# A change to a kernel

A Trainium2 kernel in Tile for eight cores. Each change is traced through the code before it is run; then its result is given, and at the end why.

## The reference

~~~python
import numpy as np
import jax
import jax.numpy as jnp
def _softmax(x, axis=-1):
    return jax.nn.softmax(x, axis=axis)
def _gelu(x):
    return jax.nn.gelu(x, approximate=True)
def _silu(x):
    return jax.nn.silu(x)
def _sigmoid(x):
    return jax.nn.sigmoid(x)
def _layernorm(x, axis=-1, eps=1e-05):
    m = jnp.mean(x, axis=axis, keepdims=True)
    v = jnp.var(x, axis=axis, keepdims=True)
    return (x - m) / jnp.sqrt(v + eps)
def _scatter_add(tgt, idx, src, axis=0):
    return tgt.at[idx].add(src)
def _segment_sum(src, seg, n):
    return jax.ops.segment_sum(src, seg, n)
kernel_name = 'mk_flamingo_gated_d1_seqx_r4_a04bdc'
def setup_float32(seed: int=0):
    np.random.seed(seed)
    _w = jnp.asarray
    def _rec_inputs():
        import jax
        import jax.numpy as jnp
        _rk = jax.random.key(0)
        x = -0.0002928 + 1 * jax.random.normal(jax.random.fold_in(_rk, 1), (16, 512, 256), jnp.float32)
        _lenS = 512 - jax.random.randint(jax.random.fold_in(_rk, 7), (16,), 0, max(1, 512 // 4) + 1, jnp.int32)
        _lenS2 = 1601 - jax.random.randint(jax.random.fold_in(_rk, 8), (16,), 0, max(1, 1601 // 4) + 1, jnp.int32)
        _ctx_1024P = jax.random.normal(jax.random.fold_in(_rk, 11), (16, 16, 256), jnp.float32)
        _ctx_1024c = jax.random.dirichlet(jax.random.fold_in(_rk, 511), 0.3 * jnp.ones((16,), jnp.float32), (16, 1601))
        _ctx_1024t = jnp.einsum('bsk,bkd->bsd', _ctx_1024c, _ctx_1024P)
        _ctx_1024t = _ctx_1024t * jax.lax.rsqrt(jnp.mean(jnp.square(_ctx_1024t)) + 1e-12) * 0.953939
        ctx_1024 = -0.000292821 + 1.00034 * (_ctx_1024t + 0.3 * jax.random.normal(jax.random.fold_in(_rk, 611), (16, 1601, 256), jnp.float32))
        _g = jax.random.normal(jax.random.fold_in(_rk, 9001), (2, 1), jnp.float32)
        _g = jnp.sign(_g) * jnp.maximum(jnp.abs(_g), 1.0) + (_g == 0) * 1.0
        g_xattn = _g[0]
        g_ffn = _g[1]
        return (x, ctx_1024, g_xattn, g_ffn)
    x, ctx_1024, g_xattn, g_ffn = _rec_inputs()
    def _L0_xattn_setup():
        import jax, jax.numpy as jnp
        import numpy as np
        HIDDEN = 256
        HEADS = 16
        HEAD_DIM = HIDDEN // HEADS
        SCALE = 1.0 / np.sqrt(HEAD_DIM).astype(np.float32)
        key = jax.random.key(0)
        ks = jax.random.split(key, 8)
        b, t = (2, 512)
        x = jax.random.normal(ks[0], (b, t, HIDDEN), dtype=jnp.float32)
        context = x
        s = 0.02
        Wq = jax.random.normal(ks[1], (HIDDEN, HIDDEN), dtype=jnp.float32) * s
        Wk = jax.random.normal(ks[2], (HIDDEN, HIDDEN), dtype=jnp.float32) * s
        Wv = jax.random.normal(ks[3], (HIDDEN, HIDDEN), dtype=jnp.float32) * s
        Wo = jax.random.normal(ks[4], (HIDDEN, HIDDEN), dtype=jnp.float32) * s
        bo = jnp.zeros((HIDDEN,), dtype=jnp.float32)
        return {'x': x, 'context': context, 'Wq': Wq, 'Wk': Wk, 'Wv': Wv, 'Wo': Wo, 'bo': bo}
    _L0_xattn_all = _L0_xattn_setup()
    _L0_xattn_in = {k: v for k, v in _L0_xattn_all.items() if k in ('Wq', 'Wk', 'Wv', 'Wo', 'bo')}
    del _L0_xattn_all
    def _L0_ffn_setup():
        import jax, jax.numpy as jnp
        import numpy as np
        CAPACITY = 2
        B, S, D, E, I = (4, 1024, 256, 8, 1024)
        key = jax.random.key(0)
        k0, k1, k2, k3, k4 = jax.random.split(key, 5)
        x = jax.random.normal(k0, (B, S, D), dtype=jnp.float32)
        gate_w = jax.random.normal(k1, (E, D), dtype=jnp.float32) * 0.006
        w_gate = jax.random.normal(k2, (E, I, D), dtype=jnp.float32) * (1.0 / np.sqrt(D))
        w_up = jax.random.normal(k3, (E, I, D), dtype=jnp.float32) * (1.0 / np.sqrt(D))
        w_down = jax.random.normal(k4, (E, D, I), dtype=jnp.float32) * (1.0 / np.sqrt(I))
        return {'x': x, 'gate_w': gate_w, 'w_gate': w_gate, 'w_up': w_up, 'w_down': w_down}
    _L0_ffn_all = _L0_ffn_setup()
    _L0_ffn_in = {k: v for k, v in _L0_ffn_all.items() if k in ('gate_w', 'w_gate', 'w_up', 'w_down')}
    del _L0_ffn_all
    return {'x': x, 'ctx_1024': ctx_1024, 'g_xattn': g_xattn, 'g_ffn': g_ffn, 'L0_xattn_Wq': _L0_xattn_in['Wq'], 'L0_xattn_Wk': _L0_xattn_in['Wk'], 'L0_xattn_Wv': _L0_xattn_in['Wv'], 'L0_xattn_Wo': _L0_xattn_in['Wo'], 'L0_xattn_bo': _L0_xattn_in['bo'], 'L0_ffn_gate_w': _L0_ffn_in['gate_w'], 'L0_ffn_w_gate': _L0_ffn_in['w_gate'], 'L0_ffn_w_up': _L0_ffn_in['w_up'], 'L0_ffn_w_down': _L0_ffn_in['w_down']}
def reference_float32(x, ctx_1024, g_xattn, g_ffn, L0_xattn_Wq, L0_xattn_Wk, L0_xattn_Wv, L0_xattn_Wo, L0_xattn_bo, L0_ffn_gate_w, L0_ffn_w_gate, L0_ffn_w_up, L0_ffn_w_down):
    import jax
    import jax.numpy as jnp
    def _L0_xattn_ref(x, context, Wq, Wk, Wv, Wo, bo):
        import jax, jax.numpy as jnp
        import numpy as np
        HIDDEN = 256
        HEADS = 16
        HEAD_DIM = HIDDEN // HEADS
        SCALE = 1.0 / np.sqrt(HEAD_DIM).astype(np.float32)
        b, t, c = x.shape
        kv_t = context.shape[1]
        q = x @ Wq.T
        k = context @ Wk.T
        v = context @ Wv.T
        q = q.reshape(b, t, HEADS, HEAD_DIM).transpose(0, 2, 1, 3)
        k = k.reshape(b, kv_t, HEADS, HEAD_DIM).transpose(0, 2, 1, 3)
        v = v.reshape(b, kv_t, HEADS, HEAD_DIM).transpose(0, 2, 1, 3)
        scores = jnp.einsum('bhqd,bhkd->bhqk', q, k) * SCALE
        causal = jnp.tril(jnp.ones((t, kv_t), dtype=bool))
        scores = jnp.where(causal[None, None, :, :], scores, -jnp.inf)
        probs = jax.nn.softmax(scores, axis=-1)
        y = jnp.einsum('bhqk,bhkd->bhqd', probs, v)
        y = y.transpose(0, 2, 1, 3).reshape(b, t, c)
        return y @ Wo.T + bo
    def _L0_ffn_ref(x, gate_w, w_gate, w_up, w_down):
        import jax, jax.numpy as jnp
        import numpy as np
        CAPACITY = 2
        B, S, D = x.shape
        E = gate_w.shape[0]
        k = S // E * CAPACITY
        logits = jnp.einsum('bsd,ed->bse', x, gate_w)
        affinity = jax.nn.softmax(logits, axis=-1)
        affinity = jnp.transpose(affinity, (0, 2, 1))
        gating, idx = jax.lax.top_k(affinity, k)
        bidx = jnp.arange(B)[:, None, None]
        x_in = x[bidx, idx]
        h = jax.nn.silu(jnp.einsum('bekd,eid->beki', x_in, w_gate)) * jnp.einsum('bekd,eid->beki', x_in, w_up)
        x_e = jnp.einsum('beki,edi->bekd', h, w_down)
        out = jnp.zeros_like(x).at[bidx, idx].add(gating[..., None] * x_e)
        return out
    x = x + jnp.tanh(g_xattn[0]) * _L0_xattn_ref(_layernorm(x, axis=-1), ctx_1024, L0_xattn_Wq, L0_xattn_Wk, L0_xattn_Wv, L0_xattn_Wo, L0_xattn_bo)
    x = x + jnp.tanh(g_ffn[0]) * _L0_ffn_ref(_layernorm(x, axis=-1), L0_ffn_gate_w, L0_ffn_w_gate, L0_ffn_w_up, L0_ffn_w_down)
    return x
_drawn_inputs = setup_float32
def setup_float32(seed=0):
    import zlib
    import numpy as np
    out = dict(_drawn_inputs(seed))
    spreads = {'L0_xattn_bo': (0.0, 0.1)}
    factors = {'L0_xattn_Wq': 8.0, 'L0_xattn_Wk': 8.0}
    for name, (base, spread) in spreads.items():
        noise = np.random.default_rng([zlib.crc32(name.encode()), seed]).standard_normal(out[name].shape)
        drawn = base * np.exp(spread * noise) if base else spread * noise
        out[name] = jnp.asarray(drawn.astype(out[name].dtype))
    for name, factor in factors.items():
        out[name] = (out[name] * factor).astype(out[name].dtype)
    return out
def setup_inputs():
    return {k: jnp.asarray(v).astype(jnp.bfloat16) for k, v in setup_float32(0).items()}
def reference(**inputs):
    out = reference_float32(**{k: v.astype(jnp.float32) for k, v in inputs.items()})
    return jax.tree.map(lambda v: v.astype(jnp.bfloat16), out)
~~~

## The kernel

This version passes the check below.

~~~python
from contextlib import ExitStack
from concourse import bass, mybir
BF = mybir.dt.bfloat16
F32 = mybir.dt.float32
I32 = mybir.dt.int32
OP = mybir.AluOpType
AF = mybir.ActivationFunctionType
AX = mybir.AxisListType
MESH = ("core_a", "core_b", "hbm")
NB = 2
NSUB = 32
SHIFT = 60.0
def input_shard_spec():
    e = (MESH, None, None)
    return {
        "x": e,
        "ctx_1024": e,
        "L0_ffn_w_gate": e,
        "L0_ffn_w_up": e,
        "L0_ffn_w_down": e,
    }
class K:
    pass
def setup(tc, ins, k):
    nc = tc.nc
    V, A, G, PE = nc.vector, nc.scalar, nc.gpsimd, nc.tensor
    c = k.const
    k.ones = c.tile([128, 128], BF, name="ones")
    G.memset(k.ones[:], 1.0)
    k.ident = c.tile([128, 128], BF, name="ident")
    G.affine_select(k.ident[:], k.ones[:], pattern=[[-1, 128]], compare_op=OP.is_equal, fill=0.0, base=0, channel_multiplier=1)
    warm = c.tile([128, 1], F32, name="warm")
    A.activation(warm[:], k.ones[:, 0:1], AF.Exp)
    k.x = [k.m2.tile([128, 4, 256], BF, name=f"x{b}", tag="m2") for b in range(NB)]
    k.ctx = [k.m2.tile([128, 4, 256], BF, name=f"ctx{b}", tag="m2") for b in range(NB)]
    k.nat = {w: k.m2.tile([128, 2, 256], BF, name=f"nat{w}", tag="m2") for w in ("Wq", "Wk", "Wv", "Wo")}
    gg = k.gg = c.tile([128, 2], BF, name="gg")
    natgw = k.natgw = c.tile([8, 256], BF, name="natgw")
    bo = k.bo = c.tile([1, 256], BF, name="bo")
    natg = k.natg = k.w4.tile([128, 8, 256], BF, name="natg", tag="w4")
    natu = k.natu = k.w4.tile([128, 8, 256], BF, name="natu", tag="w4")
    natd = k.natd = k.w4.tile([128, 2, 1024], BF, name="natd", tag="w4")
    def rows(a):
        return a.rearrange("(t p) d -> p t d", p=128)
    nc.sync.dma_start(out=k.x[0][:, 0:2], in_=rows(ins["x"][0])[:, 0:2])
    nc.scalar.dma_start(out=k.nat["Wq"][:], in_=rows(ins["L0_xattn_Wq"][:]))
    nc.sync.dma_start(out=k.x[0][:, 2:4], in_=rows(ins["x"][0])[:, 2:4])
    nc.scalar.dma_start(out=k.nat["Wk"][:], in_=rows(ins["L0_xattn_Wk"][:]))
    nc.sync.dma_start(out=k.ctx[0][:], in_=rows(ins["ctx_1024"][0, 0:512, :]))
    nc.scalar.dma_start(out=k.nat["Wv"][:], in_=rows(ins["L0_xattn_Wv"][:]))
    nc.sync.dma_start(out=gg[:, 0:1], in_=ins["g_xattn"][:].partition_broadcast(128))
    nc.sync.dma_start(out=gg[:, 1:2], in_=ins["g_ffn"][:].partition_broadcast(128))
    nc.sync.dma_start(out=natg[:], in_=rows(ins["L0_ffn_w_gate"][0]))
    nc.sync.dma_start(out=natu[:], in_=rows(ins["L0_ffn_w_up"][0]))
    nc.sync.dma_start(out=natd[:], in_=ins["L0_ffn_w_down"][0].rearrange("(t p) i -> p t i", p=128))
    nc.sync.dma_start(out=k.nat["Wo"][:], in_=rows(ins["L0_xattn_Wo"][:]))
    nc.sync.dma_start(out=bo[:], in_=ins["L0_xattn_bo"][:].unsqueeze(0))
    nc.sync.dma_start(out=natgw[:], in_=ins["L0_ffn_gate_w"][:])
    nc.sync.dma_start(out=k.x[1][:], in_=rows(ins["x"][1]))
    nc.sync.dma_start(out=k.ctx[1][:], in_=rows(ins["ctx_1024"][1, 0:512, :]))
    k.wT = {}
    for w in ("Wq", "Wk"):
        k.wT[w] = k.sb.tile([128, 2, 512], BF, name=f"T{w}")
        G.memset(k.wT[w][:].rearrange("p a (h z) -> p a h z", z=32)[:, :, :, 16:32], 0.0)
    k.mhalf = c.tile([128, 4], F32, name="mhalf")
    G.memset(k.mhalf[:], -0.5)
    pi = c.tile([128, 1], I32, name="pi")
    G.iota(pi[:], pattern=[[0, 1]], base=0, channel_multiplier=1)
    pg = c.tile([128, 4], I32, name="pg")
    V.tensor_scalar(pg[:, 0:1], pi[:], 31, None, op0=OP.bitwise_and)
    V.tensor_scalar(pg[:, 1:2], pi[:], 15, None, op0=OP.bitwise_and)
    V.tensor_scalar(pg[:, 2:3], pi[:], 4, None, op0=OP.logical_shift_right)
    V.tensor_scalar(pg[:, 3:4], pi[:], 5, None, op0=OP.logical_shift_right)
    pf = k.pf = c.tile([128, 4], F32, name="pf")
    V.tensor_copy(pf[:], pg[:])
    k.ksel = c.tile([128, 1], F32, name="ksel")
    V.tensor_scalar(k.ksel[:], pf[:, 0:1], 16.0, None, op0=OP.is_equal)
    k.jblk = c.tile([128, 4], BF, name="jblk")
    for j in range(4):
        V.tensor_scalar(k.jblk[:, j : j + 1], pf[:, 3:4], float(j), None, op0=OP.is_equal)
    k.smask = c.tile([128, NSUB], BF, name="smask")
    G.memset(k.smask[:], 0.0)
    G.affine_select(k.smask[:], k.smask[:], pattern=[[-1, NSUB]], compare_op=OP.is_ge, fill=-30000.0, base=0, channel_multiplier=1)
    k.mp = [c.tile([128, 4, 4, 32], BF, name=f"mp{i}") for i in range(2)]
    for i in range(2):
        G.memset(k.mp[i][:], 0.0)
    k.vaug = [k.sb.tile([128, 4, 16, 17], BF, name=f"vaug{b}") for b in range(NB)]
    for b in range(NB):
        G.memset(k.vaug[b][:, :, :, 16:17], 1.0)
    k.ri = [k.sb.tile([128, 4, 4, 4], F32, name=f"ri{b}") for b in range(NB)]
def setup_late(tc, k):
    nc = tc.nc
    V, G = nc.vector, nc.gpsimd
    c = k.const
    k.tri = c.tile([128, 128], BF, name="tri")
    G.affine_select(k.tri[:], k.ones[:], pattern=[[1, 128]], compare_op=OP.is_gt, fill=0.0, base=0, channel_multiplier=-1)
    k.identf = c.tile([128, 128], F32, name="identf")
    G.tensor_copy(k.identf[:], k.ident[:])
    k.iotar = c.tile([128, 128], BF, name="iotar")
    G.iota(k.iotar[:], pattern=[[1, 128]], base=0, channel_multiplier=0, allow_small_or_imprecise_dtypes=True)
    pi = c.tile([128, 1], I32, name="pi2")
    G.iota(pi[:], pattern=[[0, 1]], base=0, channel_multiplier=1)
    k.iotap = c.tile([128, 1], F32, name="iotap")
    G.tensor_copy(k.iotap[:], pi[:])
    k.ebase = c.tile([128, 32], F32, name="ebase")
    G.memset(k.ebase[:], 2.718281828459045)
    er = c.tile([128, 8], F32, name="er")
    G.iota(er[:], pattern=[[1, 8]], base=0, channel_multiplier=0, allow_small_or_imprecise_dtypes=True)
    sel = c.tile([128, 8], F32, name="sel")
    V.tensor_scalar(sel[:], er[:], k.pf[:, 2:3], None, op0=OP.is_equal)
    jn = c.tile([128, 1], F32, name="jn")
    V.tensor_scalar(jn[:], k.pf[:, 1:2], 0.0, None, op0=OP.is_gt)
    k.selj = c.tile([128, 8], BF, name="selj")
    V.tensor_scalar(k.selj[:], sel[:], jn[:, 0:1], None, op0=OP.mult)
    k.bd = c.tile([128, 8, 16], BF, name="bd")
    V.tensor_copy(k.bd[:], k.selj[:].unsqueeze(2).broadcast_to([128, 8, 16]))
    k.jw = c.tile([128, 6], F32, name="jw")
    for r in range(6):
        V.tensor_scalar(k.jw[:, r : r + 1], k.pf[:, 1:2], float(1 << (20 - 4 * r)), None, op0=OP.mult)
def weights(tc, k, which):
    nc = tc.nc
    for w in which:
        ps = k.mm.tile([128, 2, 256], BF, name="wps", tag="mm")
        for ti in range(2):
            for to in range(2):
                nc.tensor.transpose(ps[:, ti, to * 128 : to * 128 + 128], k.nat[w][:, to, ti * 128 : ti * 128 + 128], k.ident[:])
        if w in ("Wq", "Wk"):
            tv = k.wT[w][:].rearrange("p a (h z) -> p a h z", z=32)
            nc.scalar.copy(tv[:, :, :, 0:16], ps[:].rearrange("p a (h d) -> p a h d", d=16))
        else:
            t = k.wT[w] = k.sb.tile([128, 2, 256], BF, name=f"T{w}")
            if w == "Wo":
                nc.vector.tensor_scalar(t[:], ps[:], k.tg[:, 0:1], None, op0=OP.mult)
            else:
                nc.vector.tensor_copy(t[:], ps[:])
def expert_weights(tc, k):
    nc = tc.nc
    k.evg = k.big.tile([128, 8, 2, 1024], BF, name="evg")
    k.evu = k.big.tile([128, 8, 2, 1024], BF, name="evu")
    k.evd = k.big.tile([128, 8, 8, 256], BF, name="evd")
    mine = []
    for n, nat in enumerate((k.natg, k.natu, k.natd)):
        m = k.w4.tile([128, 2048], BF, name=f"mine{n}", tag="w4")
        for half in range(2):
            ps = k.mm.tile([128, 1024], BF, name="eps", tag="mm")
            for j in range(8):
                if n < 2:
                    src = nat[:, j, half * 128 : half * 128 + 128]
                else:
                    ic, dc = half * 4 + j // 2, j % 2
                    src = nat[:, dc, ic * 128 : ic * 128 + 128]
                nc.tensor.transpose(ps[:, j * 128 : j * 128 + 128], src, k.ident[:])
            nc.vector.tensor_copy(m[:, half * 1024 : half * 1024 + 1024], ps[:])
        mine.append(m)
    groups = [list(range(8))]
    dsts = (k.evg, k.evu, k.evd)
    flat = [d[:].rearrange("p e a b -> p e (a b)") for d in dsts]
    with tc.collective(replica_groups=groups, shared_outs=flat, sems=3) as cc:
        incs = []
        for n in range(3):
            incs.append(cc.remote_dma_broadcast_einops(flat[n], mine[n][:], remote_sem=cc.sems[n], repeat="R p f -> S p R f"))
        for n in range(3):
            cc.wait_inc(cc.sems[n], incs[n], acquire=[flat[n]])
def layernorm(tc, k, src, dst):
    nc = tc.nc
    V, G = nc.vector, nc.gpsimd
    st = k.small.tile([128, 4, 6], F32, name="st")
    mv = k.small.tile([128, 4, 2], F32, name="mv")
    for t in range(4):
        V.bn_stats(st[:, t, :], src[:, t, :])
        V.bn_aggr(mv[:, t, :], st[:, t, :])
    ve = k.small.tile([128, 4], F32, name="ve")
    V.tensor_scalar(ve[:], mv[:, :, 1], 1e-5, None, op0=OP.add)
    rs = k.small.tile([128, 4], F32, name="rs")
    G.tensor_tensor(rs[:], ve[:], k.mhalf[:], op=OP.pow)
    for t in range(4):
        V.tensor_scalar(dst[:, t, :], src[:, t, :], mv[:, t, 0:1], rs[:, t : t + 1], op0=OP.subtract, op1=OP.mult)
def transpose_tokens(tc, k, src, dst, copy):
    nc = tc.nc
    ps = k.mm.tile([128, 2, 512], BF, name="tps", tag="mm")
    for t in range(4):
        for dc in range(2):
            nc.tensor.transpose(ps[:, dc, t * 128 : t * 128 + 128], src[:, t, dc * 128 : dc * 128 + 128], k.ident[:])
    for dc in range(2):
        copy(dst[:, dc], ps[:, dc])
def project(tc, k, b, s):
    nc = tc.nc
    V, A, PE = nc.vector, nc.scalar, nc.tensor
    first = b == 0
    copy = A.copy if first else V.tensor_copy
    xh = k.m2.tile([128, 4, 256], BF, name="xh", tag="m2")
    layernorm(tc, k, k.x[b], xh)
    xT = k.m2.tile([128, 2, 512], BF, name="xT", tag="m2")
    cT = k.m2.tile([128, 2, 512], BF, name="cT", tag="m2")
    transpose_tokens(tc, k, k.ctx[b], cT, copy)
    transpose_tokens(tc, k, xh, xT, copy)
    s.cT = cT
    s.q = k.w4.tile([128, 4, 512], BF, name="q", tag="w4")
    s.kT = k.w4.tile([128, 4, 512], BF, name="kT", tag="w4")
    s.kb = k.m2.tile([128, 4, 4, NSUB], BF, name="kb", tag="m2")
    for g in range(4):
        ps = k.mm.tile([128, 512], F32, name="qps", tag="mm")
        for dc in range(2):
            PE.matmul(ps[:], k.wT["Wk"][:, dc, g * 128 : g * 128 + 128], cT[:, dc, :], start=dc == 0, stop=dc == 1)
        V.tensor_scalar(s.kT[:, g, :], ps[:], k.ksel[:, 0:1], None, op0=OP.add)
        V.tensor_tensor(
            s.kb[:, g],
            s.kT[:, g, 0:NSUB].unsqueeze(1).broadcast_to([128, 4, NSUB]),
            k.jblk[:].unsqueeze(2).broadcast_to([128, 4, NSUB]),
            op=OP.mult,
        )
        ps = k.mm.tile([128, 512], F32, name="qps", tag="mm")
        for dc in range(2):
            PE.matmul(ps[:], k.wT["Wq"][:, dc, g * 128 : g * 128 + 128], xT[:, dc, :], start=dc == 0, stop=dc == 1)
        if first:
            A.mul(s.q[:, g, :], ps[:], 0.25)
        else:
            V.tensor_scalar(s.q[:, g, :], ps[:], 0.25, None, op0=OP.mult)
def project_v(tc, k, b, s):
    nc = tc.nc
    V, PE = nc.vector, nc.tensor
    s.v = k.vaug[b]
    cT = s.cT
    for kp in range(2):
        ps = k.mm.tile([128, 2, 256], F32, name="vps", tag="mm")
        for k2 in range(2):
            kt = kp * 2 + k2
            for dc in range(2):
                PE.matmul(ps[:, k2, :], cT[:, dc, kt * 128 : kt * 128 + 128], k.wT["Wv"][:, dc, :], start=dc == 0, stop=dc == 1)
        V.tensor_copy(s.v[:, kp * 2 : kp * 2 + 2, :, 0:16], ps[:].rearrange("p a (h d) -> p a h d", d=16))
def stand_in(tc, k, b, s, g):
    nc = tc.nc
    V, PE = nc.vector, nc.tensor
    ps = k.mm.tile([128, 4, 4, NSUB], F32, name="mps", tag="mm")
    for qt in range(4):
        PE.matmul(ps[:, qt], s.q[:, g, qt * 128 : qt * 128 + 128], s.kb[:, g], start=True, stop=qt > 0)
        if qt == 0:
            PE.matmul(ps[:, 0], k.ident[:], k.smask[:].unsqueeze(1).broadcast_to([128, 4, NSUB]), start=False, stop=True)
    mrow = k.small.tile([128, 4, 4], F32, name="mrow")
    V.tensor_reduce(mrow[:], ps[:], axis=AX.X, op=OP.max)
    return mrow
def lower(tc, k, s, g, mrow, shift):
    nc = tc.nc
    V, PE = nc.vector, nc.tensor
    mp = k.mp[g % 2]
    V.tensor_scalar(mp[:, :, :, 16], mrow[:], -1.0, -shift, op0=OP.mult, op1=OP.add)
    mt = k.mm.tile([128, 512], BF, name="mt", tag="mm")
    for qt in range(4):
        PE.transpose(mt[:, qt * 128 : qt * 128 + 128], mp[:, qt].rearrange("p j z -> p (j z)"), k.ident[:])
    V.tensor_tensor(s.q[:, g, :], s.q[:, g, :], mt[:], op=OP.add)
def attention(tc, k, b, s):
    nc = tc.nc
    V, A, G, PE = nc.vector, nc.scalar, nc.gpsimd, nc.tensor
    s.y = k.m2.tile([128, 4, 256], BF, name="y", tag="m2")
    for g in range(4):
        lower(tc, k, s, g, stand_in(tc, k, b, s, g), SHIFT)
        if g == 0:
            project_v(tc, k, b, s)
        heads(tc, k, b, s, g)
def heads(tc, k, b, s, g):
    nc = tc.nc
    V, A, G, PE = nc.vector, nc.scalar, nc.gpsimd, nc.tensor
    y4 = s.y[:].rearrange("p t (g j d) -> p t g j d", g=4, j=4)
    pts = []
    for jp in range(2):
        for kts in ((0,), (1,), (2, 3)):
            ps = k.sc.tile([128, 2, 512], F32, name="scps", tag="sc")
            n = sum(512 - 128 * kt for kt in kts)
            pt = k.m2.tile([128, 2, n], BF, name="pt", tag="m2")
            o = 0
            for kt in kts:
                w = 512 - 128 * kt
                for u in range(2):
                    r = 32 * (2 * jp + u)
                    PE.matmul(
                        ps[:, u, o : o + w],
                        s.kT[r : r + 32, g, kt * 128 : kt * 128 + 128],
                        s.q[r : r + 32, g, kt * 128 : 512],
                        start=True,
                        stop=True,
                    )
                pts.append((pt, o))
                o += w
            A.activation(pt[:], ps[:, :, 0:n], AF.Exp)
            for kt in kts:
                _, o = pts[4 * jp + kt]
                d = pt[:, :, o : o + 128]
                G.affine_select(d, d, pattern=[[0, 2], [1, 128]], compare_op=OP.is_ge, fill=0.0, base=0, channel_multiplier=-1)
    yp = k.mm.tile([128, 4, 4, 17], F32, name="yps", tag="mm")
    for jp in range(2):
        for u in range(2):
            j = 2 * jp + u
            for qt in range(4):
                for kt in range(qt + 1):
                    pt, o = pts[4 * jp + kt]
                    o += (qt - kt) * 128
                    PE.matmul(yp[:, qt, j, :], pt[:, u, o : o + 128], s.v[:, kt, 4 * g + j, :], start=kt == 0, stop=kt == qt)
    ri = k.ri[b][:, g]
    V.reciprocal(ri, yp[:, :, :, 16])
    V.tensor_tensor(y4[:, :, g], yp[:, :, :, 0:16], ri.unsqueeze(3).broadcast_to([128, 4, 4, 16]), op=OP.mult)
def residual(tc, k, b, s):
    nc = tc.nc
    V, PE = nc.vector, nc.tensor
    yT = k.m2.tile([128, 2, 512], BF, name="yT", tag="m2")
    transpose_tokens(tc, k, s.y, yT, V.tensor_copy)
    for t in range(4):
        ps = k.mm.tile([128, 256], F32, name="ops", tag="mm")
        PE.matmul(ps[:], k.ones[0:1, :], k.bog[:], start=True, stop=False)
        for dc in range(2):
            PE.matmul(ps[:], yT[:, dc, t * 128 : t * 128 + 128], k.wT["Wo"][:, dc, :], start=False, stop=dc == 1)
        V.tensor_tensor(k.x1[b][:, t, :], k.x[b][:, t, :], ps[:], op=OP.add)
def route(tc, k, b, s):
    nc = tc.nc
    V, A, G, PE = nc.vector, nc.scalar, nc.gpsimd, nc.tensor
    sm = k.small
    s.x2 = k.sb.tile([128, 4, 256], BF, name=f"x2{b}")
    layernorm(tc, k, k.x1[b], s.x2)
    xT = k.m2.tile([128, 2, 512], BF, name="x2T", tag="m2")
    transpose_tokens(tc, k, s.x2, xT, V.tensor_copy)
    lg = k.mm.tile([128, 4, 8], F32, name="lg", tag="mm")
    for t in range(4):
        for dc in range(2):
            PE.matmul(lg[:, t, :], xT[:, dc, t * 128 : t * 128 + 128], k.gwT[:, dc, :], start=dc == 0, stop=dc == 1)
    mx = sm.tile([128, 4], F32, name="mx")
    V.tensor_reduce(mx[:], lg[:], axis=AX.X, op=OP.max)
    ex = sm.tile([128, 4, 8], F32, name="ex")
    V.tensor_tensor(ex[:], lg[:], mx[:].unsqueeze(2).broadcast_to([128, 4, 8]), op=OP.subtract)
    G.tensor_tensor(ex[:], k.ebase[:].rearrange("p (t e) -> p t e", t=4), ex[:], op=OP.pow)
    su = sm.tile([128, 4], F32, name="su")
    V.tensor_reduce(su[:], ex[:], axis=AX.X, op=OP.add)
    rr = sm.tile([128, 4], F32, name="rr")
    V.reciprocal(rr[:], su[:])
    aff = sm.tile([128, 4, 8], F32, name="aff")
    V.tensor_tensor(aff[:], ex[:], rr[:].unsqueeze(2).broadcast_to([128, 4, 8]), op=OP.mult)
    s.affb = sm.tile([128, 4, 8], BF, name="affb")
    V.tensor_scalar(s.affb[:], aff[:], k.tg[:, 1:2], None, op0=OP.mult)
    ki = sm.tile([128, 4, 8], I32, name="ki")
    V.tensor_scalar(ki[:], aff[:].bitcast(I32), 6, None, op0=OP.logical_shift_right)
    key = sm.tile([128, 4, 8], F32, name="key")
    V.tensor_copy(key[:], ki[:])
    kps = k.mm.tile([128, 512], F32, name="kps", tag="mm")
    krep = sm.tile([128, 4, 8, 16], F32, name="krep", bufs=1)
    V.tensor_copy(krep[:], key[:].unsqueeze(3).broadcast_to([128, 4, 8, 16]))
    for t in range(4):
        PE.transpose(kps[:, t * 128 : t * 128 + 128], krep[:, t].rearrange("p e j -> p (e j)"), k.identf[:])
    keyT = sm.tile([128, 512], F32, name="keyT", bufs=1)
    V.tensor_copy(keyT[:], kps[:])
    lop = k.mm.tile([128, 1], F32, name="lop", tag="mm")
    cand = k.jw[:, 0:1]
    fa = sm.tile([128, 6], BF, name="fa")
    for r in range(6):
        junk = sm.tile([128, 512], BF, name="junk", bufs=1)
        cnt = sm.tile([128, 1], F32, name="cnt")
        V.tensor_scalar(junk[:], keyT[:], cand, None, op0=OP.is_ge, op1=OP.add, accum_out=cnt[:])
        V.tensor_scalar(fa[:, r : r + 1], cnt[:], 128.0, float(1 << (20 - 4 * r)), op0=OP.is_ge, op1=OP.mult)
        if r < 5:
            PE.matmul(lop[:], k.bd[:].rearrange("p e j -> p (e j)"), fa[:, r : r + 1], start=r == 0, stop=r == 4, skip_group_check=True)
            cd = sm.tile([128, 1], F32, name="cd")
            V.tensor_tensor(cd[:], lop[:], k.jw[:, r + 1 : r + 2], op=OP.add)
            cand = cd[:]
    fs = sm.tile([128, 6, 8], BF, name="fs")
    V.tensor_tensor(fs[:], k.selj[:].unsqueeze(1).broadcast_to([128, 6, 8]), fa[:].unsqueeze(2).broadcast_to([128, 6, 8]), op=OP.mult)
    lo = k.mm.tile([128, 8], F32, name="lo", tag="mm")
    for r in range(6):
        PE.matmul(lo[:], k.ones[:], fs[:, r, :], start=r == 0, stop=r == 5)
    lob = lo[:].unsqueeze(1).broadcast_to([128, 4, 8])
    m = sm.tile([128, 2, 4, 8], BF, name="m")
    V.tensor_tensor(m[:, 0], key[:], lob, op=OP.is_gt)
    V.tensor_tensor(m[:, 1], key[:], lob, op=OP.is_equal)
    pf = k.mm.tile([128, 3, 4, 8], F32, name="pf", tag="mm")
    PE.matmul(pf[:, 0:2], k.tri[:], m[:], start=True, stop=False, skip_group_check=True)
    for sh in range(1, 4):
        PE.matmul(pf[:, 0:2, sh:4, :], k.ones[:], m[:, :, 0 : 4 - sh, :], start=False, stop=sh == 3, skip_group_check=True)
    for t in range(4):
        PE.matmul(pf[:, 2, 0, :], k.ones[:], m[:, 0, t, :], start=t == 0, stop=t == 3, skip_group_check=True)
    cg = sm.tile([128, 8], F32, name="cg")
    V.tensor_scalar(cg[:], pf[:, 2, 0, :], -999.0, None, op0=OP.add)
    zq = sm.tile([128, 4, 8], F32, name="zq")
    V.tensor_tensor(zq[:], pf[:, 1], cg[:].unsqueeze(1).broadcast_to([128, 4, 8]), op=OP.add)
    V.tensor_tensor(zq[:], zq[:], m[:, 1], op=OP.mult)
    zg = sm.tile([128, 4, 8], F32, name="zg")
    V.scalar_tensor_tensor(zg[:], pf[:, 0], -999.0, m[:, 0], op0=OP.add, op1=OP.mult)
    pos = sm.tile([128, 4, 8], F32, name="pos")
    V.scalar_tensor_tensor(pos[:], zg[:], 999.0, zq[:], op0=OP.add, op1=OP.add)
    s.S = []
    for eh in range(2):
        S = k.w4.tile([128, 4, 4, 128], BF, name="S", tag="w4")
        for e4 in range(4):
            E = G if e4 == 3 else V
            for t in range(4):
                E.tensor_scalar(S[:, t, e4, :], k.iotar[:], pos[:, t, eh * 4 + e4 : eh * 4 + e4 + 1], None, op0=OP.is_equal)
        s.S.append(S)
    s.posb = sm.tile([128, 32], BF, name="posb")
    V.tensor_copy(s.posb[:], pos[:].rearrange("p t e -> p (t e)"))
    pp = k.mm.tile([32, 128], BF, name="pp", tag="mm")
    PE.transpose(pp[:], s.posb[:], k.ident[:])
    pT = sm.tile([32, 128], BF, name="pT")
    V.tensor_copy(pT[:], pp[:])
    s.pd = k.dram.tile([32, 128], BF, name=f"pd{b}")
    nc.sync.dma_start(out=s.pd[:], in_=pT[:])
def scatter_matrix(tc, k, b, s):
    nc = tc.nc
    s.GT = []
    for th in range(2):
        pb = k.w4.tile([128, 2048], BF, name="pb", tag="w4")
        nc.sync.dma_start(out=pb[:], in_=s.pd[th * 16 : th * 16 + 16, :].rearrange("a b -> (a b)").partition_broadcast(128))
        gt = k.w4.tile([128, 2, 8, 128], BF, name="GT", tag="w4")
        nc.vector.tensor_scalar(gt[:].rearrange("p a b c -> p (a b c)"), pb[:], k.iotap[:, 0:1], None, op0=OP.is_equal)
        s.GT.append(gt)
def ffn(tc, k, b, s):
    nc = tc.nc
    V, A, G, PE = nc.vector, nc.scalar, nc.gpsimd, nc.tensor
    xin = k.w4.tile([128, 2, 8, 128], BF, name="xin", tag="w4")
    for eh in range(2):
        for dc in range(2):
            ps = k.mm.tile([128, 512], F32, name="gps", tag="mm")
            for t in range(4):
                PE.matmul(ps[:], s.x2[:, t, dc * 128 : dc * 128 + 128], s.S[eh][:, t].rearrange("p e j -> p (e j)"), start=t == 0, stop=t == 3)
            A.copy(xin[:, dc, eh * 4 : eh * 4 + 4, :].rearrange("p e j -> p (e j)"), ps[:])
    gp = k.mm.tile([128, 8], F32, name="gp", tag="mm")
    for e in range(8):
        for t in range(4):
            PE.matmul(gp[:, e : e + 1], s.S[e // 4][:, t, e % 4, :], s.affb[:, t, e : e + 1], start=t == 0, stop=t == 3)
    gate = k.small.tile([128, 8], F32, name="gate")
    V.tensor_copy(gate[:], gp[:])
    xe = k.w4.tile([128, 8, 256], BF, name="xe", tag="w4")
    for e in range(8):
        h = k.m2.tile([128, 8, 128], BF, name="h", tag="m2")
        for hf in range(2):
            ps = k.sc.tile([128, 2, 512], F32, name="fps", tag="sc")
            for n, w in enumerate((k.evg, k.evu)):
                for i4 in range(4):
                    ic = hf * 4 + i4
                    for dc in range(2):
                        PE.matmul(ps[:, n, i4 * 128 : i4 * 128 + 128], w[:, e, dc, ic * 128 : ic * 128 + 128], xin[:, dc, e, :], start=dc == 0, stop=dc == 1)
            th = k.tt.tile([128, 512], BF, name="th")
            A.activation(th[:], ps[:, 0, :], AF.Silu)
            V.tensor_tensor(h[:, hf * 4 : hf * 4 + 4, :].rearrange("p a b -> p (a b)"), th[:], ps[:, 1, :], op=OP.mult)
        pd = k.mm.tile([128, 256], F32, name="pd", tag="mm")
        for ic in range(8):
            PE.matmul(pd[:], h[:, ic, :], k.evd[:, e, ic, :], start=ic == 0, stop=ic == 7)
        A.mul(xe[:, e, :], pd[:], gate[:, e : e + 1])
    scatter_matrix(tc, k, b, s)
    s.ob = k.m2.tile([128, 4, 256], BF, name="ob", tag="m2")
    for t in range(4):
        ps = k.mm.tile([128, 256], F32, name="sps", tag="mm")
        for e in range(8):
            PE.matmul(ps[:], s.GT[t // 2][:, t % 2, e, :], xe[:, e, :], start=e == 0, stop=e == 7)
        V.tensor_tensor(s.ob[:, t, :], k.x1[b][:, t, :], ps[:], op=OP.add)
def collect(tc, k, b, s, outs):
    nc = tc.nc
    o = outs[0].rearrange("(r two) (t p) d -> two t p r d", two=2, p=128)
    ev = [k.w4.tile([128, 8, 256], BF, name="ev", tag="w4") for t in range(4)]
    with tc.collective(replica_groups=[list(range(8))], shared_outs=[e[:] for e in ev], sems=4) as cc:
        incs = [cc.remote_dma_broadcast_einops(ev[t][:], s.ob[:, t, :], remote_sem=cc.sems[t], repeat="R p f -> S p R f") for t in range(4)]
        for t in range(4):
            cc.wait_inc(cc.sems[t], incs[t], acquire=[ev[t][:]])
    for t in range(4):
        nc.sync.dma_start(out=o[b, t], in_=ev[t][:])
def kernel(tc, ins, outs):
    nc = tc.nc
    k = K()
    with ExitStack() as st:
        k.const = st.enter_context(tc.sbuf_pool(name="const", bufs=1))
        k.sb = st.enter_context(tc.sbuf_pool(name="sb", bufs=1))
        k.big = st.enter_context(tc.sbuf_pool(name="big", bufs=1))
        k.w4 = st.enter_context(tc.sbuf_pool(name="w4", bufs=9))
        k.m2 = st.enter_context(tc.sbuf_pool(name="m2", bufs=17))
        k.tt = st.enter_context(tc.sbuf_pool(name="tt", bufs=2))
        k.small = st.enter_context(tc.sbuf_pool(name="small", bufs=2))
        k.sc = st.enter_context(tc.psum_pool(name="sc", bufs=2))
        k.mm = st.enter_context(tc.psum_pool(name="mm", bufs=4))
        k.dram = st.enter_context(tc.tile_pool(name="dram", bufs=1, space=bass.MemoryType.DRAM))
        k.x1 = [k.sb.tile([128, 4, 256], F32, name=f"x1{b}") for b in range(NB)]
        setup(tc, ins, k)
        s = [K() for _ in range(NB)]
        weights(tc, k, ("Wq", "Wk"))
        project(tc, k, 0, s[0])
        weights(tc, k, ("Wv",))
        k.tg = k.const.tile([128, 2], F32, name="tg")
        nc.scalar.activation(k.tg[:], k.gg[:], AF.Tanh)
        attention(tc, k, 0, s[0])
        expert_weights(tc, k)
        project(tc, k, 1, s[1])
        setup_late(tc, k)
        weights(tc, k, ("Wo",))
        gw = k.mm.tile([128, 2, 8], BF, name="gwps", tag="mm")
        for dc in range(2):
            nc.tensor.transpose(gw[:, dc, :], k.natgw[:, dc * 128 : dc * 128 + 128], k.ident[0:8, 0:8])
        k.gwT = k.const.tile([128, 2, 8], BF, name="gwT")
        nc.vector.tensor_copy(k.gwT[:], gw[:])
        k.bog = k.const.tile([1, 256], BF, name="bog")
        nc.vector.tensor_scalar(k.bog[:], k.bo[:], k.tg[0:1, 0:1], None, op0=OP.mult)
        attention(tc, k, 1, s[1])
        residual(tc, k, 0, s[0])
        route(tc, k, 0, s[0])
        residual(tc, k, 1, s[1])
        route(tc, k, 1, s[1])
        ffn(tc, k, 0, s[0])
        collect(tc, k, 0, s[0], outs)
        ffn(tc, k, 1, s[1])
        collect(tc, k, 1, s[1], outs)
~~~

## The check

Each version is built for the chip and then run in the instruction-level simulator with its race detector on. The run must end, and the outputs must be finite and agree with the reference within bounds. A version can fail by a data race, a semaphore race, a deadlock, NaN or inf, wrong values, a read of memory that it has not written, or a refusal by the build. The simulator fills memory that was never written with NaN and refuses most reads of bytes that still belong to an earlier tile. Tile gives a tile its slot at its first write; tiles of one tag take their slots in the order in which the code first writes them, while other ready work may be reordered; a deadlock over slots is found when the kernel is built.

## Change 1, to the kernel above

~~~diff
--- before.py
+++ after.py
@@ -1,4 +1,4 @@
-from contextlib import ExitStack
+from contextlib import ExitStack, nullcontext
 from concourse import bass, mybir
 BF = mybir.dt.bfloat16
 F32 = mybir.dt.float32
@@ -31,9 +31,9 @@
     G.affine_select(k.ident[:], k.ones[:], pattern=[[-1, 128]], compare_op=OP.is_equal, fill=0.0, base=0, channel_multiplier=1)
     warm = c.tile([128, 1], F32, name="warm")
     A.activation(warm[:], k.ones[:, 0:1], AF.Exp)
-    k.x = [k.m2.tile([128, 4, 256], BF, name=f"x{b}", tag="m2") for b in range(NB)]
-    k.ctx = [k.m2.tile([128, 4, 256], BF, name=f"ctx{b}", tag="m2") for b in range(NB)]
-    k.nat = {w: k.m2.tile([128, 2, 256], BF, name=f"nat{w}", tag="m2") for w in ("Wq", "Wk", "Wv", "Wo")}
+    k.x = [k.m2.tile([128, 4, 256], BF, name=f"x{b}", tag="x", bufs=2) for b in range(NB)]
+    k.ctx = [k.m2.tile([128, 4, 256], BF, name=f"ctx{b}", tag="ctx", bufs=2) for b in range(NB)]
+    k.nat = {w: k.m2.tile([128, 2, 256], BF, name=f"nat{w}", tag="nat", bufs=4) for w in ("Wq", "Wk", "Wv", "Wo")}
     gg = k.gg = c.tile([128, 2], BF, name="gg")
     natgw = k.natgw = c.tile([8, 256], BF, name="natgw")
     bo = k.bo = c.tile([1, 256], BF, name="bo")
@@ -102,8 +102,6 @@
     G.iota(pi[:], pattern=[[0, 1]], base=0, channel_multiplier=1)
     k.iotap = c.tile([128, 1], F32, name="iotap")
     G.tensor_copy(k.iotap[:], pi[:])
-    k.ebase = c.tile([128, 32], F32, name="ebase")
-    G.memset(k.ebase[:], 2.718281828459045)
     er = c.tile([128, 8], F32, name="er")
     G.iota(er[:], pattern=[[1, 8]], base=0, channel_multiplier=0, allow_small_or_imprecise_dtypes=True)
     sel = c.tile([128, 8], F32, name="sel")
@@ -188,16 +186,16 @@
     V, A, PE = nc.vector, nc.scalar, nc.tensor
     first = b == 0
     copy = A.copy if first else V.tensor_copy
-    xh = k.m2.tile([128, 4, 256], BF, name="xh", tag="m2")
+    xh = k.m2.tile([128, 4, 256], BF, name="xh", tag="pj", bufs=3)
     layernorm(tc, k, k.x[b], xh)
-    xT = k.m2.tile([128, 2, 512], BF, name="xT", tag="m2")
-    cT = k.m2.tile([128, 2, 512], BF, name="cT", tag="m2")
+    xT = k.m2.tile([128, 2, 512], BF, name="xT", tag="pj", bufs=3)
+    cT = k.m2.tile([128, 2, 512], BF, name="cT", tag="pj", bufs=3)
     transpose_tokens(tc, k, k.ctx[b], cT, copy)
     transpose_tokens(tc, k, xh, xT, copy)
     s.cT = cT
     s.q = k.w4.tile([128, 4, 512], BF, name="q", tag="w4")
     s.kT = k.w4.tile([128, 4, 512], BF, name="kT", tag="w4")
-    s.kb = k.m2.tile([128, 4, 4, NSUB], BF, name="kb", tag="m2")
+    s.kb = k.m2.tile([128, 4, 4, NSUB], BF, name="kb", tag="nat", bufs=4)
     for g in range(4):
         ps = k.mm.tile([128, 512], F32, name="qps", tag="mm")
         for dc in range(2):
@@ -228,80 +226,108 @@
             for dc in range(2):
                 PE.matmul(ps[:, k2, :], cT[:, dc, kt * 128 : kt * 128 + 128], k.wT["Wv"][:, dc, :], start=dc == 0, stop=dc == 1)
         V.tensor_copy(s.v[:, kp * 2 : kp * 2 + 2, :, 0:16], ps[:].rearrange("p a (h d) -> p a h d", d=16))
-def stand_in(tc, k, b, s, g):
+def issue_after(tc, ins):
+    return tc.issue_after(ins.ins) if ins is not None else nullcontext()
+def stand_in(tc, k, s, g, after):
     nc = tc.nc
     V, PE = nc.vector, nc.tensor
     ps = k.mm.tile([128, 4, 4, NSUB], F32, name="mps", tag="mm")
-    for qt in range(4):
-        PE.matmul(ps[:, qt], s.q[:, g, qt * 128 : qt * 128 + 128], s.kb[:, g], start=True, stop=qt > 0)
-        if qt == 0:
-            PE.matmul(ps[:, 0], k.ident[:], k.smask[:].unsqueeze(1).broadcast_to([128, 4, NSUB]), start=False, stop=True)
+    with issue_after(tc, after):
+        for qt in range(4):
+            PE.matmul(ps[:, qt], s.q[:, g, qt * 128 : qt * 128 + 128], s.kb[:, g], start=True, stop=qt > 0)
+            if qt == 0:
+                PE.matmul(ps[:, 0], k.ident[:], k.smask[:].unsqueeze(1).broadcast_to([128, 4, NSUB]), start=False, stop=True)
     mrow = k.small.tile([128, 4, 4], F32, name="mrow")
     V.tensor_reduce(mrow[:], ps[:], axis=AX.X, op=OP.max)
     return mrow
-def lower(tc, k, s, g, mrow, shift):
+def lower(tc, k, s, g, mrow, shift, after):
     nc = tc.nc
     V, PE = nc.vector, nc.tensor
     mp = k.mp[g % 2]
     V.tensor_scalar(mp[:, :, :, 16], mrow[:], -1.0, -shift, op0=OP.mult, op1=OP.add)
     mt = k.mm.tile([128, 512], BF, name="mt", tag="mm")
-    for qt in range(4):
-        PE.transpose(mt[:, qt * 128 : qt * 128 + 128], mp[:, qt].rearrange("p j z -> p (j z)"), k.ident[:])
+    with issue_after(tc, after):
+        for qt in range(4):
+            PE.transpose(mt[:, qt * 128 : qt * 128 + 128], mp[:, qt].rearrange("p j z -> p (j z)"), k.ident[:])
     V.tensor_tensor(s.q[:, g, :], s.q[:, g, :], mt[:], op=OP.add)
-def attention(tc, k, b, s):
-    nc = tc.nc
-    V, A, G, PE = nc.vector, nc.scalar, nc.gpsimd, nc.tensor
-    s.y = k.m2.tile([128, 4, 256], BF, name="y", tag="m2")
-    for g in range(4):
-        lower(tc, k, s, g, stand_in(tc, k, b, s, g), SHIFT)
-        if g == 0:
-            project_v(tc, k, b, s)
-        heads(tc, k, b, s, g)
-def heads(tc, k, b, s, g):
-    nc = tc.nc
-    V, A, G, PE = nc.vector, nc.scalar, nc.gpsimd, nc.tensor
-    y4 = s.y[:].rearrange("p t (g j d) -> p t g j d", g=4, j=4)
-    pts = []
-    for jp in range(2):
-        for kts in ((0,), (1,), (2, 3)):
-            ps = k.sc.tile([128, 2, 512], F32, name="scps", tag="sc")
-            n = sum(512 - 128 * kt for kt in kts)
-            pt = k.m2.tile([128, 2, n], BF, name="pt", tag="m2")
-            o = 0
-            for kt in kts:
-                w = 512 - 128 * kt
-                for u in range(2):
-                    r = 32 * (2 * jp + u)
-                    PE.matmul(
-                        ps[:, u, o : o + w],
-                        s.kT[r : r + 32, g, kt * 128 : kt * 128 + 128],
-                        s.q[r : r + 32, g, kt * 128 : 512],
-                        start=True,
-                        stop=True,
-                    )
-                pts.append((pt, o))
-                o += w
-            A.activation(pt[:], ps[:, :, 0:n], AF.Exp)
-            for kt in kts:
-                _, o = pts[4 * jp + kt]
-                d = pt[:, :, o : o + 128]
-                G.affine_select(d, d, pattern=[[0, 2], [1, 128]], compare_op=OP.is_ge, fill=0.0, base=0, channel_multiplier=-1)
-    yp = k.mm.tile([128, 4, 4, 17], F32, name="yps", tag="mm")
-    for jp in range(2):
+KTS = ((0,), (1,), (2, 3))
+LAG = 3
+def scores(tc, k, b, s, g, jp, kts):
+    nc = tc.nc
+    ps = k.sc.tile([128, 2, 512], F32, name="scps", tag="sc")
+    n = sum(512 - 128 * kt for kt in kts)
+    pt = k.pt.tile([128, 2, n], BF, name=f"pt{kts[0]}")
+    o = 0
+    for kt in kts:
+        w = 512 - 128 * kt
+        for u in range(2):
+            r = 32 * (2 * jp + u)
+            last = nc.tensor.matmul(
+                ps[:, u, o : o + w],
+                s.kT[r : r + 32, g, kt * 128 : kt * 128 + 128],
+                s.q[r : r + 32, g, kt * 128 : 512],
+                start=True,
+                stop=True,
+            )
+        o += w
+    nc.scalar.activation(pt[:], ps[:, :, 0:n], AF.Exp)
+    o = 0
+    for kt in kts:
+        d = pt[:, :, o : o + 128]
+        nc.gpsimd.affine_select(d, d, pattern=[[0, 2], [1, 128]], compare_op=OP.is_ge, fill=0.0, base=0, channel_multiplier=-1)
+        o += 512 - 128 * kt
+    return pt, last
+def values(tc, k, b, s, g, jp, kts, pt):
+    nc = tc.nc
+    V, PE = nc.vector, nc.tensor
+    if jp == 0 and kts[0] == 0:
+        s.yp = k.mm.tile([128, 4, 4, 17], F32, name="yps", tag="mm")
+    yp = s.yp
+    o = 0
+    for kt in kts:
         for u in range(2):
             j = 2 * jp + u
-            for qt in range(4):
-                for kt in range(qt + 1):
-                    pt, o = pts[4 * jp + kt]
-                    o += (qt - kt) * 128
-                    PE.matmul(yp[:, qt, j, :], pt[:, u, o : o + 128], s.v[:, kt, 4 * g + j, :], start=kt == 0, stop=kt == qt)
-    ri = k.ri[b][:, g]
-    V.reciprocal(ri, yp[:, :, :, 16])
-    V.tensor_tensor(y4[:, :, g], yp[:, :, :, 0:16], ri.unsqueeze(3).broadcast_to([128, 4, 4, 16]), op=OP.mult)
+            for qt in range(kt, 4):
+                p = o + (qt - kt) * 128
+                PE.matmul(yp[:, qt, j, :], pt[:, u, p : p + 128], s.v[:, kt, 4 * g + j, :], start=kt == 0 and j == 0 and qt == 0, stop=kt == qt, skip_group_check=True)
+        o += 512 - 128 * kt
+    if jp == 1 and kts[0] == 2:
+        y4 = s.y[:].rearrange("p t (g j d) -> p t g j d", g=4, j=4)
+        ri = k.ri[b][:, g]
+        V.reciprocal(ri, yp[:, :, :, 16])
+        V.tensor_tensor(y4[:, :, g], yp[:, :, :, 0:16], ri.unsqueeze(3).broadcast_to([128, 4, 4, 16]), op=OP.mult)
+def attention(tc, k, s, batches, hooks):
+    chunks = [(b, g, jp, kts) for b in batches for g in range(4) for jp in range(2) for kts in KTS]
+    for b in batches:
+        s[b].y = k.m2.tile([128, 4, 256], BF, name="y", tag="y", bufs=2)
+    pts = []
+    mrow = stand_in(tc, k, s[batches[0]], 0, None)
+    lower(tc, k, s[batches[0]], 0, mrow, SHIFT, None)
+    project_v(tc, k, batches[0], s[batches[0]])
+    for c in range(len(chunks) + LAG):
+        if c in hooks:
+            hooks[c]()
+        last = None
+        if c < len(chunks):
+            b, g, jp, kts = chunks[c]
+            pt, last = scores(tc, k, b, s[b], g, jp, kts)
+            pts.append(pt)
+        if c >= LAG:
+            b, g, jp, kts = chunks[c - LAG]
+            with issue_after(tc, last):
+                values(tc, k, b, s[b], g, jp, kts, pts[c - LAG])
+        if c + 6 < len(chunks):
+            b, g = chunks[c - c % 6 + 6][0:2]
+            if c % 6 == 1:
+                mrow = stand_in(tc, k, s[b], g, last)
+                if g == 0:
+                    project_v(tc, k, b, s[b])
+            if c % 6 == 3:
+                lower(tc, k, s[b], g, mrow, SHIFT, last)
 def residual(tc, k, b, s):
     nc = tc.nc
     V, PE = nc.vector, nc.tensor
-    yT = k.m2.tile([128, 2, 512], BF, name="yT", tag="m2")
+    yT = k.m2.tile([128, 2, 512], BF, name="yT", tag="pj", bufs=3)
     transpose_tokens(tc, k, s.y, yT, V.tensor_copy)
     for t in range(4):
         ps = k.mm.tile([128, 256], F32, name="ops", tag="mm")
@@ -315,7 +341,7 @@
     sm = k.small
     s.x2 = k.sb.tile([128, 4, 256], BF, name=f"x2{b}")
     layernorm(tc, k, k.x1[b], s.x2)
-    xT = k.m2.tile([128, 2, 512], BF, name="x2T", tag="m2")
+    xT = k.m2.tile([128, 2, 512], BF, name="x2T", tag="pj", bufs=3)
     transpose_tokens(tc, k, s.x2, xT, V.tensor_copy)
     lg = k.mm.tile([128, 4, 8], F32, name="lg", tag="mm")
     for t in range(4):
@@ -325,7 +351,7 @@
     V.tensor_reduce(mx[:], lg[:], axis=AX.X, op=OP.max)
     ex = sm.tile([128, 4, 8], F32, name="ex")
     V.tensor_tensor(ex[:], lg[:], mx[:].unsqueeze(2).broadcast_to([128, 4, 8]), op=OP.subtract)
-    G.tensor_tensor(ex[:], k.ebase[:].rearrange("p (t e) -> p t e", t=4), ex[:], op=OP.pow)
+    A.activation(ex[:], ex[:], AF.Exp)
     su = sm.tile([128, 4], F32, name="su")
     V.tensor_reduce(su[:], ex[:], axis=AX.X, op=OP.add)
     rr = sm.tile([128, 4], F32, name="rr")
@@ -425,7 +451,7 @@
     V.tensor_copy(gate[:], gp[:])
     xe = k.w4.tile([128, 8, 256], BF, name="xe", tag="w4")
     for e in range(8):
-        h = k.m2.tile([128, 8, 128], BF, name="h", tag="m2")
+        h = k.m2.tile([128, 8, 128], BF, name="h", tag="pj", bufs=3)
         for hf in range(2):
             ps = k.sc.tile([128, 2, 512], F32, name="fps", tag="sc")
             for n, w in enumerate((k.evg, k.evu)):
@@ -441,7 +467,7 @@
             PE.matmul(pd[:], h[:, ic, :], k.evd[:, e, ic, :], start=ic == 0, stop=ic == 7)
         A.mul(xe[:, e, :], pd[:], gate[:, e : e + 1])
     scatter_matrix(tc, k, b, s)
-    s.ob = k.m2.tile([128, 4, 256], BF, name="ob", tag="m2")
+    s.ob = k.m2.tile([128, 4, 256], BF, name="ob", tag="y", bufs=2)
     for t in range(4):
         ps = k.mm.tile([128, 256], F32, name="sps", tag="mm")
         for e in range(8):
@@ -464,8 +490,9 @@
         k.const = st.enter_context(tc.sbuf_pool(name="const", bufs=1))
         k.sb = st.enter_context(tc.sbuf_pool(name="sb", bufs=1))
         k.big = st.enter_context(tc.sbuf_pool(name="big", bufs=1))
-        k.w4 = st.enter_context(tc.sbuf_pool(name="w4", bufs=9))
-        k.m2 = st.enter_context(tc.sbuf_pool(name="m2", bufs=17))
+        k.w4 = st.enter_context(tc.sbuf_pool(name="w4", bufs=10))
+        k.m2 = st.enter_context(tc.sbuf_pool(name="m2", bufs=2))
+        k.pt = st.enter_context(tc.sbuf_pool(name="pt", bufs=2))
         k.tt = st.enter_context(tc.sbuf_pool(name="tt", bufs=2))
         k.small = st.enter_context(tc.sbuf_pool(name="small", bufs=2))
         k.sc = st.enter_context(tc.psum_pool(name="sc", bufs=2))
@@ -479,21 +506,20 @@
         weights(tc, k, ("Wv",))
         k.tg = k.const.tile([128, 2], F32, name="tg")
         nc.scalar.activation(k.tg[:], k.gg[:], AF.Tanh)
-        attention(tc, k, 0, s[0])
-        expert_weights(tc, k)
-        project(tc, k, 1, s[1])
-        setup_late(tc, k)
-        weights(tc, k, ("Wo",))
-        gw = k.mm.tile([128, 2, 8], BF, name="gwps", tag="mm")
-        for dc in range(2):
-            nc.tensor.transpose(gw[:, dc, :], k.natgw[:, dc * 128 : dc * 128 + 128], k.ident[0:8, 0:8])
-        k.gwT = k.const.tile([128, 2, 8], BF, name="gwT")
-        nc.vector.tensor_copy(k.gwT[:], gw[:])
-        k.bog = k.const.tile([1, 256], BF, name="bog")
-        nc.vector.tensor_scalar(k.bog[:], k.bo[:], k.tg[0:1, 0:1], None, op0=OP.mult)
-        attention(tc, k, 1, s[1])
-        residual(tc, k, 0, s[0])
-        route(tc, k, 0, s[0])
+        def late():
+            setup_late(tc, k)
+            weights(tc, k, ("Wo",))
+            gw = k.mm.tile([128, 2, 8], BF, name="gwps", tag="mm")
+            for dc in range(2):
+                nc.tensor.transpose(gw[:, dc, :], k.natgw[:, dc * 128 : dc * 128 + 128], k.ident[0:8, 0:8])
+            k.gwT = k.const.tile([128, 2, 8], BF, name="gwT")
+            nc.vector.tensor_copy(k.gwT[:], gw[:])
+            k.bog = k.const.tile([1, 256], BF, name="bog")
+            nc.vector.tensor_scalar(k.bog[:], k.bo[:], k.tg[0:1, 0:1], None, op0=OP.mult)
+        def finish0():
+            residual(tc, k, 0, s[0])
+            route(tc, k, 0, s[0])
+        attention(tc, k, s, (0, 1), {3: lambda: expert_weights(tc, k), 12: lambda: project(tc, k, 1, s[1]), 18: late, 27: finish0})
         residual(tc, k, 1, s[1])
         route(tc, k, 1, s[1])
         ffn(tc, k, 0, s[0])
~~~

### Trace

1. Hunks in order.
 - Import of `nullcontext`.
 - `x`, `ctx`, `nat` leave tag "m2" for own tags (2, 2 and 4 slots).
 - `ebase` is removed.
 - `xh`, `xT`, `cT` move to tag "pj" (3 slots); `kb` moves to "nat".
 - `stand_in` and `lower` get `after`; their PE work sits inside `issue_after`.
 - `attention`/`heads` become `scores`, `values` and one loop of 48 chunks with LAG 3. `yps` now has one `start`.
 - `yT`, `x2T`, `h` go to "pj"; `ob` goes to "y".
 - The softmax power becomes an `Exp` on ScalarE.
 - Pools: w4 10, m2 2, new pt 2.
 - `kernel` runs later phases as hooks at 3, 12, 18 and 27.

2. Space, bytes per partition, small tiles padded to 32.
 - const: ones, ident, tri, iotar, bd at 256 (1280); natgw, bo, bog, identf at 512 (2048); mp 2048; smask 64; seventeen at 32 (544). Total 5984.
 - sb: x1 8192, TWq and TWk 4096, vaug 4352, ri 512, TWv and TWo 2048, x2 4096. Total 23296.
 - big: 3 x 32768 = 98304. w4: 10 x 4096 = 40960.
 - m2: 4096 + 4096 + 4096 + 6144 + 4096 = 22528. pt: 2 x (2048 + 1536 + 1536) = 10240. tt: 2048.
 - small: 2 x 2016 plus krep, keyT, junk 5120 = 9152.
 - Sum: 212512. The Trainium skill's SBUF page gives 224 KiB less a 16 KiB descriptor scratch, about 208 KiB. It fits, with about 300 bytes left. The margin is thin, and anything the collectives allocate unseen is not in the printed lines.

3. PSUM space. `scps` and `fps` are 4 KiB, two banks each, two slots: 4 banks. mm has 4 slots of one bank. `yps` is 272 fp32 = 1088 bytes. Eight banks, full and legal.

4. Does a single `start` give right sums in `yps`? `start=kt == 0 and j == 0 and qt == 0` fires once per group, at jp 0, u 0, qt 0. The PSUM page says that `first_mm` clears the bits of the whole 2 KiB bank on the written quadrants; M is 128, so all four. Then (qt 1, j 0) finds clear bits and overwrites, and j 1 likewise. Middle trip, chunk kts=(1,): qt 1..3 find bits set on their columns and add. jp 1, j 2, kt 0: bits still clear, so overwrite. Last, kt 3: qt 3 adds. Four starts per bank would have broken the now interleaved groups; one does not.

5. Could the starting matmul be issued late? It reads `pt[:, 0, 0:128]`, which waits for the GpSimd `affine_select`, while qt 1 reads 128:256, written only by the `Exp`. So qt 1 is ready first. If it ran ahead, the start would clear its bit and kt 1 would overwrite. Tile orders two TensorE accesses of one bank of a tensor by queue order, and matmuls complete in program order. That closes the suspicion, so long as the queue order is the traced one, as that rule gives.

6. Offsets in `values`: for kts=(2,3), kt 2 begins at 0 with width 256; after `o += 512 - 128 * kt`, kt 3 begins at 256. `scores` writes kt 2 at 0:256 and kt 3 at 256:384. For kt 2, qt 3, p = 128. They agree. The mask loop resets `o = 0` and hits 0:128 and 256:384, the diagonals.

7. Do two pt slots suffice for a lag of three? The names `pt0`, `pt1`, `pt2` are separate tags, as the differing names in the bufs=1 pools are. Chunk 0 takes pt0 slot 0, chunk 3 slot 1. Chunk 6 needs chunk 0's slot, whose reader `values(0)` was traced in trip 3, behind `scores(3)`. At the tail, trips 48 to 50 have `last = None` and drain chunks 45 to 47. No cycle.

8. sc: chunk c waits for the `Exp` of c-2, which waits for a pt slot freed by `values(c-8)`, traced in trip c-5. Each `issue_after` edge points to an earlier-traced matmul, so these edges form no loop.

9. mm: `yps` for group g opens at trip 6g+3 and closes at 6g+8, so one is live at a time. The other three slots serve `mps`, `mt`, `vps` and hook tiles. Trip 12 inserts two `tps` and eight `qps`, each drained by its copy alone. At trip 27 `finish0` runs before the new `yps` opens; route's `lop`, `lo`, `pf` are consumed in turn. Nothing holds four at once.

10. Phase order in trips.
 - `project_v(0)` and `lower` for group 0 precede the loop. Trip 1: `chunks[6]` gives g 1; trip 3 lowers it; trip 6 scores it.
 - Trip 19: `chunks[24]` is (1, 0); batch 1's q came at trip 12. `project_v(1)` runs there, long before its first use at trip 27. Trip 21 lowers it.
 - Last: trips 37 and 39 handle chunk 42; trip 42 fails `c + 6 < 48`.
 - `values(23)` runs at trip 26, so `y` of batch 0 is whole at trip 27. `gwT`, `bog`, `TWo`, `tri` come at trip 18.

11. Other tags.
 - nat: four loads, then `kb0` takes a slot freed by the Wq or Wk transposes; `kb1` at trip 12 takes another; natWo stays until 18.
 - pj: `cT1` is held from 12 to 19 with two slots beside it.
 - y: y0, y1, ob0 after `residual(0)`, ob1 after `residual(1)`.
 - w4: natg, natu, natd, kT0, q0, three `mine`, kT1, q1 make ten; S of trip 27 reuses freed ones. In `ffn(0)`: four S, xin, xe, two pb, two GT make ten, after q1 and kT1 are free. In `ffn(0)` `pb` waits on the later `GT`, but both are among the ten.

12. Other operands. `A.activation(ex[:], ex[:], AF.Exp)` is an fp32 SBUF to SBUF ACTIVATE; ex is at most 0, so it is bounded, and `su` and keys follow from it. `ebase` has no other reader. `mp[0]` is reused by batch 1 with column 16 rewritten, ordered by tracked accesses. Row tiles u 0 and u 1 of `scps` go to different banks, since one u spans 2 KiB.

13. The collective at trip 3 has its operands: natg, natu, natd are loaded in `setup`, `mine` is copied before the sends, and evg, evu, evd are first read in `ffn`. Each semaphore keeps its own increment and wait.

14. Weighing. The riskiest access is the accumulation into `yps` under one `start`, closed by the whole-bank clear and by TensorE queue order; next is the thin margin in SBUF. No fault is found; the forecast is that the version passes.

Verdict before the run: it passes the check (chance of passing: 82 in 100).

### Result

The version passed the check.

## Why change 1 passed

A near version produced NaN or inf:

~~~text
concourse.bass_interp.WorkerFailure: Worker process crashed during simulation: 1 (exit code 1), 3 (exit code 1), 4 (exit code 1), 5 (exit code 1)
Worker 1 raised bass_rust.NonfiniteError: ri0_199 has 64 nonfinite elements, 0.1953125%
(The other workers' errors are in this exception's `raised`, and on stderr.)
~~~

From that version to this one:

~~~diff
--- before.py
+++ after.py
@@ -290,5 +290,5 @@
             for qt in range(kt, 4):
                 p = o + (qt - kt) * 128
-                PE.matmul(yp[:, qt, j, :], pt[:, u, p : p + 128], s.v[:, kt, 4 * g + j, :], start=kt == 0, stop=kt == qt, skip_group_check=True)
+                PE.matmul(yp[:, qt, j, :], pt[:, u, p : p + 128], s.v[:, kt, 4 * g + j, :], start=kt == 0 and j == 0 and qt == 0, stop=kt == qt, skip_group_check=True)
         o += 512 - 128 * kt
     if jp == 1 and kts[0] == 2:
~~~

The riskiest place is the chunked accumulation into `yps`. In the near version `start=kt == 0` fires for every `qt` and `j`: eight times in the first chunk of each `jp`, 16 per group. The PSUM page of the Trainium skill gives the deciding rule: a `first_mm` matmul clears the bits of its whole 2 KiB bank on the quadrants written, not the data. After the eight starts of a `jp` only the columns of the last, `qt` 3 with `j` 1 (`j` 3 in the second `jp`), keep their bits among that `jp`'s pairs. The `kt` 1 matmuls then overwrite the `kt` 0 sums of the other pairs with `qt` of 1 or more; for `qt` 2, `kt` 1 and 2 then add normally.

The message's `ri0_199 has 64 nonfinite elements` fits, though it does not name the step. Early rows of query block `qt` 1 keep only the few keys of `kt` 1, and their `Exp` takes the score less 60 and less a maximum over the first 32 keys, which are lost; likely some underflow, column 16 is 0 and `V.reciprocal` gives inf.

The line `start=kt == 0 and j == 0 and qt == 0` clears once; every other first write finds a clear bit and overwrites, and later ones add. In the earlier kernel `start=kt == 0` was safe because `for kt in range(qt + 1)` was innermost, so each sum closed before the next start.

On a chip. No chip run of this version is shown, and a pass in the simulator leaves that open.

The trace in hindsight. The forecast was right, and step 4 decided it by the whole-bank clear. One number in it matches no line: "Four starts per bank would have broken" the groups. Four starts among open groups would break them too, but the old rule `start=kt == 0`, as in the near version, makes 16 starts per group, eight per `jp`. The space total of step 2 recounts to 212512 bytes, about 300 under about 212,800.

Step 5 rested on a condition, "so long as the queue order is the traced one"; the run shows values within bounds, which settles it for the schedule built here. The pass also settles for the build the doubt of step 2 over unseen space the collectives may take.

To carry over. When a change interleaves accumulation groups that share a PSUM bank and quadrants, count every `start` in issue order: one that fires while another group in that bank is unfinished makes that group's next matmul overwrite its partial sum.
